# A change to a kernel

A Trainium2 kernel in raw Bass. Each change is traced through the code before it is run; then its result is given, and at the end why.

## The inputs

From the reference program:

~~~python
kernel_name = 'mk_adaln_d1_jaxref_r4_82917f'
_drawn_inputs = setup_inputs
def setup_inputs(seed: int=0):
    np.random.seed(seed)
    _w = jnp.asarray
    def _L0_attn_setup():
        import jax, jax.numpy as jnp
        import numpy as np
        B, S, DIN, DIM = (1, 1024, 256, 256)
        NH, NKV = (16, 4)
        HD = DIM // NH
        GS = NH // NKV
        key = jax.random.key(seed)
        ks = jax.random.split(key, 5)
        def w(k, shape, fan_in):
            return jax.random.normal(k, shape, jnp.float32) * fan_in ** (-0.5)
        return {'x': jax.random.normal(ks[0], (B, S, DIN), jnp.float32), 'wq': w(ks[1], (DIM, DIN), DIN), 'wk': w(ks[2], (NKV * HD, DIN), DIN), 'wv': w(ks[3], (NKV * HD, DIN), DIN), 'wo': w(ks[4], (DIM, DIM), DIM)}
    _L0_attn_in = _L0_attn_setup()
    def _L0_ffn_setup():
        import jax, jax.numpy as jnp
        import numpy as np
        HIDDEN = 256
        INTER = 1024
        key = jax.random.key(seed)
        k1, k2, k3, k4, k5 = jax.random.split(key, 5)
        hidden_states = jax.random.normal(k1, (4, 512, HIDDEN), dtype=jnp.float32)
        W1 = jax.random.normal(k2, (HIDDEN, INTER), dtype=jnp.float32) * (1.0 / np.sqrt(HIDDEN))
        b1 = jax.random.normal(k3, (INTER,), dtype=jnp.float32) * 0.02
        W2 = jax.random.normal(k4, (INTER, HIDDEN), dtype=jnp.float32) * (1.0 / np.sqrt(INTER))
        b2 = jax.random.normal(k5, (HIDDEN,), dtype=jnp.float32) * 0.02
        return {'hidden_states': hidden_states, 'W1': W1, 'b1': b1, 'W2': W2, 'b2': b2}
    _L0_ffn_in = _L0_ffn_setup()
    _L0_c = _w((lambda *s: np.random.randn(*s).astype(np.float32) * 0.05)(2, 256))
    _L0_wmod = _w((lambda *s: np.random.randn(*s).astype(np.float32) * 0.05)(256, 6 * 256) * 256 ** (-0.5))
    _d = {'L0_attn_x': _L0_attn_in['x'], 'L0_attn_wq': _L0_attn_in['wq'], 'L0_attn_wk': _L0_attn_in['wk'], 'L0_attn_wv': _L0_attn_in['wv'], 'L0_attn_wo': _L0_attn_in['wo'], 'L0_ffn_W1': _L0_ffn_in['W1'], 'L0_ffn_b1': _L0_ffn_in['b1'], 'L0_ffn_W2': _L0_ffn_in['W2'], 'L0_ffn_b2': _L0_ffn_in['b2'], 'L0_c': _L0_c, 'L0_wmod': _L0_wmod}
    _x0 = _d['L0_attn_x']
    _d['L0_attn_x'] = jax.random.normal(jax.random.fold_in(jax.random.key(seed), 1), (2, 2048, 256), dtype=_x0.dtype)
    del _x0
    return _d
def setup_inputs(seed=0):
    import zlib
    import numpy as np
    out = dict(_drawn_inputs(seed))
    spreads = {}
    factors = {'L0_ffn_b1': 8.0, 'L0_ffn_b2': 8.0}
    for name, (base, spread) in spreads.items():
        noise = np.random.default_rng([zlib.crc32(name.encode()), seed]).standard_normal(out[name].shape)
        drawn = base * np.exp(spread * noise) if base else spread * noise
        out[name] = jnp.asarray(drawn.astype(out[name].dtype))
    for name, factor in factors.items():
        out[name] = (out[name] * factor).astype(out[name].dtype)
    return out
~~~

## The kernel

This version passes the check below. Parts that the changes do not touch are left out, as marked.

~~~python
from contextlib import ExitStack
import numpy as np
import concourse.bass as bass
from concourse import mybir
F32 = mybir.dt.float32
BF16 = mybir.dt.bfloat16
ACT = mybir.ActivationFunctionType
ALU = mybir.AluOpType
AX_X = mybir.AxisListType.X
B, S, D = 2, 2048, 256
HEADS, GROUPS, HD = 16, 4, 16
GH = HEADS // GROUPS
INTER = 1024
EPS = 1e-5
SCALE = float(HD) ** -0.5
P = 128
CHUNK = 512
CT = CHUNK // P
CHUNKS = S // CHUNK
TILES = S // P
DH = D // P
MT = INTER // P
HALF_HEADS = HEADS // DH
Q_PARTS = (0, 0, 0, 1, 1, 2)
K_PARTS = (0, 1, 2, 0, 1, 0)
ROWS = len(Q_PARTS) * HD
SHIFT_ROWS = ROWS + 2
VW = 32
CREDIT = 2
BEGUN = 1
DMA = 16
NEG = -3.0e38
BANKS = 8
MISC = 7
SCORE_BANKS = (0, 1, 2, 3)
MAX_BANKS = (4, 5)
OUT_BANK = 6
def make_plan():
    def maxima(c, g):
        return [("max", c, g, m, i, k) for m in range(GH) for i in range(CT) for k in range(c + 1)]
    def project(c):
        first = [("fill", "xT", c, n) for n in range(DH)]
        return first, [("fill", "q", c, n) for n in range(DH)] + [("fill", "kv", c, 0), ("fill", "v", c, 0)]
    def feed(c):
        wo = [("fill", "ctxT", c, n) for n in range(DH)] + [("fill", "wo", c, n) for n in range(CT // 2)]
        up = [("fill", "hT", c, n) for n in range(DH)] + [("fill", "up", c, n) for n in range(MT)]
        down = [("fill", "down", c, n) for n in range(CT * 2)]
        return wo, up, down
    plan = []
    first, second = project(0)
    plan += [("ln1", 0), ("fill", "mod", 0, 0), ("xn1", 0)] + first + second + [("fill", "mod", 0, 1)]
    plan += maxima(0, 0) + [("maxrows", 0, 0), ("scale",)]
    rounds = [(c, g) for c in range(CHUNKS) for g in range(GROUPS)]
    units = [(c, g, j) for c, g in rounds for j in range(CT * (c + 1))]
    start = {r: units.index((*r, 0)) for r in rounds}
    at = {n: [] for n in range(len(units))}
    for n, (c, g) in enumerate(rounds):
        length = CT * (c + 1)
        pieces = []
        if n:
            pieces.append(("fill", "oT", *rounds[n - 1]))
        if c + 1 < CHUNKS:
            first, second = project(c + 1)
            if g == 0:
                pieces += [("ln1", c + 1)] + pieces[:0]
                pieces.append(("xn1", c + 1))
                pieces += first
            elif g == 1:
                pieces += second
        if c:
            wo, up, down = feed(c - 1)
            if g == 0:
                pieces += wo[:3]
            elif g == 1:
                pieces += wo[3:] + [("ln2", c - 1), ("xn2", c - 1)] + up[:4]
            elif g == 2:
                pieces += up[4:]
            else:
                pieces += down
        for k, piece in enumerate(pieces):
            at[start[(c, g)] + k * length // len(pieces)].append(piece)
    for n in range(1, len(rounds)):
        a, z = max(0, start[rounds[n - 1]] - 2), start[rounds[n]] - 2
        steps = maxima(*rounds[n])
        for k, step in enumerate(steps):
            at[a + k * (z - a) // len(steps)].append(step)
        at[z].append(("maxrows", *rounds[n]))
    for n, unit in enumerate(units):
        plan.append(("unit", *unit))
        plan += at[n]
    wo, up, down = feed(CHUNKS - 1)
    plan += [("last", *units[-1]), ("fill", "oT", *rounds[-1])] + wo
    plan += [("ln2", CHUNKS - 1), ("xn2", CHUNKS - 1)] + up + down
    return plan
def number(plan):
    first = next(n for n, s in enumerate(plan) if s[0] == "unit")
    last = next(n for n, s in enumerate(plan) if s[0] == "last")
    fills, uses = {}, [0] * BANKS
    ring, at = (MISC,) + SCORE_BANKS, 0
    for n, step in enumerate(plan):
        if step[0] != "fill":
            continue
        if step[1] == "down" and step[3] % 4:
            fills[step] = fills[(*step[:3], step[3] - 1)]
            continue
        if first < n < last:
            bank = MISC
        else:
            bank, at = ring[at % len(ring)], at + 1
        fills[step] = (len(set(fills.values())), bank, uses[bank])
        uses[bank] += 1
    return fills, uses
def adaln_block(nc, x, w_q, w_kv, w_o, w_up, b_up, w_down, b_down, cond, w_mod, out):
    plan = make_plan()
    fills, uses = number(plan)
    N_FILLS = len(set(fills.values()))
    N_UNITS = sum(s[0] == "unit" for s in plan)
    N_MAX = sum(s[0] in ("max", "maxrows") for s in plan)
    N_ROUNDS = CHUNKS * GROUPS
    unit_no = {s[1:]: n for n, s in enumerate(s for s in plan if s[0] == "unit")}
    max_no = {s: n for n, s in enumerate(s for s in plan if s[0] in ("max", "maxrows"))}
    diag_no = {u: n for n, u in enumerate(u for u in unit_no if u[2] >= CT * u[0])}
    N_DIAG = len(diag_no)
    assert N_MAX % 2 == 0
    with ExitStack() as ctx:
        def sb(name, shape, dt=F32):
            return ctx.enter_context(nc.sbuf_tensor(name, shape, dt))
        def sem(name):
            return ctx.enter_context(nc.semaphore(name))
        psum = ctx.enter_context(nc.psum_tensor("psum", [P, BANKS, CHUNK], F32))
        wq = sb("wq", [P, DH, D])
        wkv = sb("wkv", [P, DH, P])
        wo = sb("wo", [P, DH, D])
        wup = sb("wup", [P, DH, INTER])
# ... lines 135 to 138 left out
        wo_g = sb("wo_g", [P, DH, D])
# ... lines 140 to 146 left out
        mod = sb("mod", [P, 4 * DH])
        gate = sb("gate", [P, 2 * D])
# ... lines 149 to 154 left out
        xs = sb("xs", [P, CHUNKS, CT, D])
# ... lines 156 to 160 left out
        hT = sb("hT", [P, DH, CHUNK])
# ... lines 162 to 164 left out
        q_stack = sb("q_stack", [P, 2, HEADS, CHUNK], BF16)
        k_stack = sb("k_stack", [P, GROUPS, S], BF16)
        values = sb("values", [P, TILES, GROUPS, VW])
# ... lines 168 to 172 left out
        probs = sb("probs", [P, 2, GH, CHUNK])
# ... lines 174 to 176 left out
        ctxT = sb("ctxT", [P, DH, CHUNK])
        relu = sb("relu", [P, MT, CHUNK])
# ... lines 179 to 185 left out
        s_out = [sem(f"out_stored{c}") for c in range(CHUNKS)]
        s_fill = sem("fill_ready")
        s_drained = [sem(f"bank_drained{n}") for n in range(BANKS)]
        s_max_ready = sem("max_scores_ready")
        s_max_free = sem("max_scores_free")
        s_neg = sem("neg_max_steps")
        s_scores = sem("scores_ready")
        s_exp = sem("exp_done")
        s_masked = sem("masked")
        s_pv = sem("values_done")
# ... lines 196 to 216 left out
        STACK_DMAS = len(Q_PARTS) * (DH + 1)
        def bank_of(step):
            return fills[step][1]
        def score_bank(pair):
            return psum[:, 2 * pair:2 * pair + 2, :]
        def unit_columns(c, j):
            return max(0, j - CT * c) * P
        def slices(m, n=P):
            return slice(m * n, (m + 1) * n)
        def fills_before(step):
            return len({fills[s] for s in plan[:plan.index(step)] if s[0] == "fill"})
        def shape_oT(bank):
            return psum[:, bank, :].rearrange("p (i m v) -> p i m v", i=CT, m=GH)
        norms = [s for s in plan if s[0] in ("ln1", "ln2")]
        xns = [s for s in plan if s[0] in ("xn1", "xn2")]
        N_LN = len(norms)
        splits = [(c, n) for c in range(CHUNKS) for n in range(DH + 1)]
        N_SPLIT = len(splits)
        def wait_drained(eng, b, step):
            _, bank, k = fills[step]
            eng.wait_ge(s_drained[bank], b * uses[bank] + k + 1 + BEGUN)
        def wait_filled(eng, b, step):
            eng.wait_ge(s_fill, b * N_FILLS + fills[step][0] + 1 + BEGUN)
        block = ctx.enter_context(nc.Block())
        def wait_apart(eng, semaphore, value):
            eng.wait_ge(semaphore, value)
            eng.sem_inc(s_apart, 1)
        @block.sync
        def _(sp):
# ... lines 246 to 253 left out
            with sp.Fori(0, B) as b:
# ... lines 255 to 258 left out
                for step in plan:
                    kind = step[0]
                    if kind == "fill" and step[1] in ("q", "kv"):
                        _, what, c, n = step
# ... lines 263 to 276 left out
                    elif kind == "fill" and step[1] == "down" and step[3] % 4 == 3:
                        _, _, c, n = step
                        wait_drained(sp, b, step)
                        sp.dma_start(out[bass.ds(b, 1), slices(2 * c + n // 4, CHUNK // 2), :]
                                     .rearrange("a (t p) d -> p (a t) d", p=P),
                                     xs[:, c, slices(n // 4, 2), :]).then_inc(s_out[c], 16)
# ... lines 283 to 285 left out
        def _(pool):
# ... lines 287 to 297 left out
            with pool.Fori(0, B) as b:
                for step in plan:
# ... lines 300 to 323 left out
                    elif kind == "fill" and step[1] in ("q", "kv"):
                        _, what, c, n = step
                        n = n if what == "q" else DH
                        k = splits.index((c, n))
                        _, bank, k_bank = fills[step]
                        wait_apart(pool, s_drained[bank], b * uses[bank] + k_bank + 1 + BEGUN)
                        nc.gpsimd.tensor_copy(part[1][:, n, :], rest[:, n, :]).then_inc(s_mid, 1)
                        pool.wait_ge(s_mid, b * N_SPLIT + k + 1)
                        nc.gpsimd.tensor_tensor(part[2][:, n, :], rest[:, n, :], part[1][:, n, :],
                                                ALU.subtract).then_inc(s_lo, 1)
                    elif kind == "unit" and step[1:] in diag_no:
                        u, first = unit_no[step[1:]], unit_columns(step[1], step[3])
                        for pair in range(2):
                            wait_apart(pool, s_exp, b * 2 * N_UNITS + 2 * u + pair + 1 + CREDIT)
                            p = probs[:, u % 2, slices(pair, 2), first:first + P]
                            nc.gpsimd.affine_select(out=p, in_=p, compare_op=ALU.is_ge, fill=0.0, base=0,
                                                    pattern=[[0, 2], [1, P]],
                                                    channel_multiplier=-1).then_inc(s_masked, 1)
        @block.scalar
        def _(act):
# ... lines 344 to 350 left out
            with act.Fori(0, B) as b:
                for step in plan:
                    kind = step[0]
                    if kind == "unit":
                        _, c, g, j = step
                        u, first = unit_no[(c, g, j)], unit_columns(c, j)
                        for pair in range(2):
                            act.wait_ge(s_scores, b * 2 * N_UNITS + 2 * u + pair + 1)
                            nc.scalar.activation(probs[:, u % 2, slices(pair, 2), first:],
                                                 score_bank(pair)[:, :, first:], ACT.Exp,
                                                 scale=SCALE).then_inc(s_exp, 1)
                    if kind == "last" or (kind == "unit" and j == 0 and u > 0):
                        n = N_ROUNDS if kind == "last" else GROUPS * c + g
                        act.wait_ge(s_pv, b * N_ROUNDS + n)
                        nc.scalar.activation(o_sb[:], psum[:, OUT_BANK, :], ACT.Copy).then_inc(s_o, 1)
                    if kind != "fill":
                        continue
                    _, what, c, n = step
# ... lines 369 to 392 left out
        def _(dve):
# ... lines 394 to 404 left out
            with dve.Fori(0, B) as b:
                dve.wait_ge(s_fill, b * N_FILLS + BEGUN)
                nc.vector.tensor_copy(silu_rep[:], silu[:, :, bass.ds(b, 1)].to_broadcast([P, DH, P])).then_inc(s_rep, 1)
                for step in plan:
                    kind = step[0]
                    if kind == "max":
# ... lines 411 to 417 left out
                        else:
                            wide = (i + 1) * P
                            wait_apart(dve, s_max_ready, b * N_MAX + n + 1)
                            nc.vector.tensor_tensor_reduce(scratch[:, n % 2, 0:wide], psum[:, bank, 0:wide],
                                                           causal[:, CHUNK - wide:], 1.0, NEG, ALU.add, ALU.max,
                                                           to).then_inc(s_max_free, 1)
                    elif kind == "maxrows":
                        _, c, g = step
                        n, r = max_no[step], GROUPS * c + g
                        dve.wait_ge(s_max_free, b * N_MAX + n + CREDIT)
# ... lines 428 to 434 left out
                        dve.wait_ge(s_negrow, (b * N_ROUNDS + r) * DMA + DMA)
                        dve.wait_ge(s_max_ready, b * N_MAX + n + 1)
                        nc.vector.tensor_copy(neg_rows[:], psum[:].bitcast(BF16)[0:2 * GH * CT, MAX_BANKS[n % 2], 0:P])\
                            .then_inc(s_max_free, 1)
# ... lines 439 to 453 left out
                    elif kind in ("xn1", "xn2"):
# ... lines 455 to 457 left out
                        for i in range(CT):
                            last = nc.vector.tensor_scalar(xn[:, i, :], xs[:, c, i, :], mv[:, i, 0:1],
                                                           rstd[:, i:i + 1], ALU.subtract, ALU.mult)
                        last.then_inc(s_xn, 1)
                    if kind != "fill":
                        continue
                    _, what, c, n = step
                    bank = bank_of(step)
                    done = s_drained[bank]
                    if what == "mod" and n == 0:
# ... lines 468 to 474 left out
                    elif what == "mod":
# ... lines 476 to 499 left out
                    elif what == "oT":
# ... lines 501 to 505 left out
                        nc.vector.tensor_tensor(ctx_tok[:, :, n, :].rearrange("p i (m d) -> p i m d", m=GH),
                                                o[:, :, :, 0:HD],
                                                inv_sum[:].unsqueeze(3).to_broadcast([P, CT, GH, HD]),
                                                ALU.mult).then_inc(done, 1)
                    elif what == "wo" or (what == "down" and n % 4 == 3):
                        if what == "down":
                            n = n // 4
                            dve.wait_ge(s_bias, b * CHUNKS + c + 1)
                        wait_filled(dve, b, step)
                        to = xs[:, c, slices(n, 2), :]
# ... lines 516 to 518 left out
        def _(pe):
# ... lines 520 to 522 left out
            def values_of(b, u, c, g, j):
                first = unit_columns(c, j)
                if j == 0:
                    pe.wait_ge(s_o, b * N_ROUNDS + GROUPS * c + g + BEGUN)
                    wait_drained(pe, b, ("fill", "v", c, 0))
                pe.wait_ge(s_exp, b * 2 * N_UNITS + 2 * u + 2 + CREDIT)
                if (c, g, j) in diag_no:
                    pe.wait_ge(s_masked, b * 2 * N_DIAG + 2 * diag_no[(c, g, j)] + 2)
                ends = j == CT * (c + 1) - 1
                for m in range(GH):
                    last = nc.tensor.matmul(psum[slices(m, VW), OUT_BANK, first:], values[:, j, g, :],
                                            probs[:, u % 2, m, first:], start=(j == 0), stop=ends,
                                            skip_group_check=True)
                if ends:
                    last.then_inc(s_pv, 1)
            with pe.Fori(0, B) as b:
                before = None
                for step in plan:
                    kind = step[0]
                    if kind == "unit":
                        _, c, g, j = step
                        u, first = unit_no[(c, g, j)], unit_columns(c, j)
                        if u == 0:
                            for s in plan[:plan.index(step)]:
                                if s[0] == "fill" and bank_of(s) in SCORE_BANKS:
                                    wait_drained(pe, b, s)
                        if j == 0:
                            pe.wait_ge(s_negrow, (b * N_ROUNDS + GROUPS * c + g + 1) * DMA + DMA)
                        for pair in range(2):
                            pe.wait_ge(s_exp, b * 2 * N_UNITS + 2 * u + pair - 1 + CREDIT)
                            for h in range(2 * pair, 2 * pair + 2):
                                last = nc.tensor.matmul(psum[:, SCORE_BANKS[h], first:],
                                                        k_stack[0:SHIFT_ROWS, g, slices(j)],
                                                        q_stack[0:SHIFT_ROWS, c % 2, GH * g + h, first:],
                                                        start=True, stop=True)
                            last.then_inc(s_scores, 1)
                        if before:
                            values_of(b, *before)
                        before = (u, c, g, j)
                    elif kind == "last":
                        values_of(b, *before)
# ... lines 564 to 584 left out
                    _, what, c, n = step
                    _, bank, k_bank = fills[step]
                    to = psum[:, bank, :]
                    if not (what == "down" and n % 4):
                        pe.wait_ge(s_drained[bank], b * uses[bank] + k_bank + BEGUN)
                    if what == "mod" and n == 0:
                        pe.wait_ge(s_rep, b + 1)
                        for col, (which, half) in enumerate((w, h) for w in (0, 1, 3, 4) for h in range(DH)):
                            for k in range(DH):
# ... lines 594 to 596 left out
                    elif what == "mod":
# ... lines 598 to 606 left out
                    elif what in ("q", "kv"):
                        for k in range(DH):
                            if n == 0:
                                wait_drained(pe, b, ("fill", "xT", c, k))
                            w = wq[:, k, slices(n)] if what == "q" else wkv[:, k, :]
                            last = nc.tensor.matmul(to, w, hT[:, k, :], start=(k == 0), stop=(k == DH - 1))
# ... lines 613 to 627 left out
                    elif what == "wo":
                        pe.wait_ge(s_scaled, 3 * b + 3 + BEGUN)
                        for i in range(2):
                            for k in range(DH):
                                wait_drained(pe, b, ("fill", "ctxT", c, k))
                                last = nc.tensor.matmul(to[:, slices(i, D)], ctxT[:, k, slices(2 * n + i)],
                                                        wo_g[:, k, :], start=(k == 0), stop=(k == DH - 1))
                    elif what == "up":
                        for k in range(DH):
                            if n == 0:
                                wait_drained(pe, b, ("fill", "hT", c, k))
                            last = nc.tensor.matmul(to, wup[:, k, slices(n)], hT[:, k, :],
                                                    start=(k == 0), stop=(k == DH - 1))
                    elif what == "down":
                        i, half = n % 4 // 2, n % 2
                        for k in range(half * MT // 2, (half + 1) * MT // 2):
                            if n < 2:
                                wait_drained(pe, b, ("fill", "up", c, k))
                            last = nc.tensor.matmul(to[:, slices(i, D)], relu[:, k, slices(2 * (n // 4) + i)],
                                                    wdown_g[:, k, :], start=(k == 0), stop=(k == MT - 1))
                    if not (what == "down" and n % 4 < 3):
                        last.then_inc(s_fill, 1)
def kernel(L0_attn_x, L0_attn_wq, L0_attn_wk, L0_attn_wv, L0_attn_wo, L0_ffn_W1, L0_ffn_b1, L0_ffn_W2, L0_ffn_b2,
           L0_c, L0_wmod):
    import concourse.bacc as bacc
    from concourse.bass_utils import run_bass_kernel_spmd
    def by_channel(w, heads):
        return w.reshape(heads, HD, D).transpose(1, 0, 2).reshape(heads * HD, D)
    wq = np.asarray(L0_attn_wq).reshape(DH, HALF_HEADS * HD, D)
    w_q = np.concatenate([by_channel(w, HALF_HEADS) for w in wq], 0).T
    w_kv = np.concatenate([np.asarray(L0_attn_wv), by_channel(np.asarray(L0_attn_wk), GROUPS)], 0).T
    arrays = {
        "x": np.asarray(L0_attn_x), "w_q": w_q, "w_kv": w_kv, "w_o": np.asarray(L0_attn_wo).T,
        "w_up": np.asarray(L0_ffn_W1), "b_up": np.asarray(L0_ffn_b1).reshape(MT, P).T,
        "w_down": np.asarray(L0_ffn_W2), "b_down": np.asarray(L0_ffn_b2),
        "cond": np.asarray(L0_c).T, "w_mod": np.asarray(L0_wmod),
    }
    arrays = {name: np.ascontiguousarray(a) for name, a in arrays.items()}
    nc = bacc.Bacc("TRN2", target_bir_lowering=False, num_devices=1)
    args = [nc.dram_tensor(name, a.shape, mybir.dt.from_np(a.dtype), kind="ExternalInput").ap()
            for name, a in arrays.items()]
    out = nc.dram_tensor("out", (B, S, D), F32, kind="ExternalOutput").ap()
    adaln_block(nc, *args, out)
    r = run_bass_kernel_spmd(nc, [arrays], core_ids=[0])
    return r.results[0]["out"]
~~~

## The check

Each version is built for the chip and then run in the instruction-level simulator with its race detector on. The run must end, and the outputs must be finite and agree with the reference within bounds. A version can fail by a data race, a semaphore race, a deadlock, NaN or inf, wrong values, a read of memory that it has not written, or a refusal by the build. The simulator fills memory that was never written with NaN and refuses most reads of bytes that still belong to an earlier tile.

## Change 1, to the kernel above

~~~diff
--- before.py
+++ after.py
@@ -35,93 +35,89 @@
 SCORE_BANKS = (0, 1, 2, 3)
 MAX_BANKS = (4, 5)
 OUT_BANK = 6
+PIECES = {"q": DH, "kv": DH, "wo": 2, "up": DH, "down": MT}
 def make_plan():
+    def fill(what, c, count):
+        return [("fill", what, c, n, p) for n in range(count) for p in range(PIECES.get(what, 1))]
     def maxima(c, g):
         return [("max", c, g, m, i, k) for m in range(GH) for i in range(CT) for k in range(c + 1)]
     def project(c):
-        first = [("fill", "xT", c, n) for n in range(DH)]
-        return first, [("fill", "q", c, n) for n in range(DH)] + [("fill", "kv", c, 0), ("fill", "v", c, 0)]
-    def feed(c):
-        wo = [("fill", "ctxT", c, n) for n in range(DH)] + [("fill", "wo", c, n) for n in range(CT // 2)]
-        up = [("fill", "hT", c, n) for n in range(DH)] + [("fill", "up", c, n) for n in range(MT)]
-        down = [("fill", "down", c, n) for n in range(CT * 2)]
-        return wo, up, down
-    plan = []
-    first, second = project(0)
-    plan += [("ln1", 0), ("fill", "mod", 0, 0), ("xn1", 0)] + first + second + [("fill", "mod", 0, 1)]
-    plan += maxima(0, 0) + [("maxrows", 0, 0), ("scale",)]
+        return fill("q", c, DH) + fill("kv", c, 1) + fill("v", c, 1)
     rounds = [(c, g) for c in range(CHUNKS) for g in range(GROUPS)]
     units = [(c, g, j) for c, g in rounds for j in range(CT * (c + 1))]
     start = {r: units.index((*r, 0)) for r in rounds}
-    at = {n: [] for n in range(len(units))}
+    placed = []
+    def spread(steps, begin, end):
+        for n, step in enumerate(steps):
+            placed.append((begin + (n + 0.5) * (end - begin) / len(steps), len(placed), step))
+    for u, (c, g, j) in enumerate(units):
+        placed.append((u, len(placed), ("scores", c, g, j, 0)))
+        placed.append((u + 0.5, len(placed), ("scores", c, g, j, 1)))
+        if u + 1 < len(units):
+            placed.append((u + 1.75, len(placed), ("values", c, g, j)))
     for n, (c, g) in enumerate(rounds):
-        length = CT * (c + 1)
+        begin, end = start[(c, g)], start[(c, g)] + CT * (c + 1)
         pieces = []
         if n:
-            pieces.append(("fill", "oT", *rounds[n - 1]))
+            pc, pg = rounds[n - 1]
+            placed.append((begin + 1.3, len(placed), ("fill", "oT", pc, pg, 0)))
         if c + 1 < CHUNKS:
-            first, second = project(c + 1)
             if g == 0:
-                pieces += [("ln1", c + 1)] + pieces[:0]
-                pieces.append(("xn1", c + 1))
-                pieces += first
+                placed.append((begin, len(placed), ("ln1", c + 1)))
+                placed.append((begin + 1, len(placed), ("xn1", c + 1)))
+                pieces += fill("xT", c + 1, DH)
             elif g == 1:
-                pieces += second
+                pieces += project(c + 1)
         if c:
-            wo, up, down = feed(c - 1)
+            before = c - 1
             if g == 0:
-                pieces += wo[:3]
+                pieces += fill("ctxT", before, DH) + fill("wo", before, CT // 2)
             elif g == 1:
-                pieces += wo[3:] + [("ln2", c - 1), ("xn2", c - 1)] + up[:4]
+                placed.append((begin, len(placed), ("ln2", before)))
+                placed.append((begin + 1, len(placed), ("xn2", before)))
+                pieces += fill("hT", before, DH) + fill("up", before, MT)[:MT // 2]
             elif g == 2:
-                pieces += up[4:]
+                pieces += fill("up", before, MT)[MT // 2:]
             else:
-                pieces += down
-        for k, piece in enumerate(pieces):
-            at[start[(c, g)] + k * length // len(pieces)].append(piece)
-    for n in range(1, len(rounds)):
-        a, z = max(0, start[rounds[n - 1]] - 2), start[rounds[n]] - 2
-        steps = maxima(*rounds[n])
-        for k, step in enumerate(steps):
-            at[a + k * (z - a) // len(steps)].append(step)
-        at[z].append(("maxrows", *rounds[n]))
-    for n, unit in enumerate(units):
-        plan.append(("unit", *unit))
-        plan += at[n]
-    wo, up, down = feed(CHUNKS - 1)
-    plan += [("last", *units[-1]), ("fill", "oT", *rounds[-1])] + wo
-    plan += [("ln2", CHUNKS - 1), ("xn2", CHUNKS - 1)] + up + down
-    return plan
-def number(plan):
-    first = next(n for n, s in enumerate(plan) if s[0] == "unit")
-    last = next(n for n, s in enumerate(plan) if s[0] == "last")
-    fills, uses = {}, [0] * BANKS
-    ring, at = (MISC,) + SCORE_BANKS, 0
-    for n, step in enumerate(plan):
-        if step[0] != "fill":
-            continue
-        if step[1] == "down" and step[3] % 4:
-            fills[step] = fills[(*step[:3], step[3] - 1)]
-            continue
-        if first < n < last:
-            bank = MISC
-        else:
-            bank, at = ring[at % len(ring)], at + 1
-        fills[step] = (len(set(fills.values())), bank, uses[bank])
-        uses[bank] += 1
+                pieces += fill("down", before, CT // 2)
+        spread(pieces, begin + (1.5 if g == 0 else 0.2), end)
+        if n + 1 < len(rounds):
+            a, z = max(0, begin - LEAD), end - LEAD
+            spread(maxima(*rounds[n + 1]), a, z)
+            placed.append((z, len(placed), ("negmax", *rounds[n + 1])))
+            placed.append((z + 0.5, len(placed), ("maxrows", *rounds[n + 1])))
+    head = [("ln1", 0)] + fill("mod", 0, 1) + [("xn1", 0)] + fill("xT", 0, DH) + project(0)
+    head += [("fill", "gate", 0, 0, 0)] + maxima(0, 0) + [("negmax", 0, 0), ("maxrows", 0, 0), ("scale",)]
+    end = CHUNKS - 1
+    tail = [("values", *units[-1]), ("fill", "oT", *rounds[-1], 0)] + fill("ctxT", end, DH) + fill("wo", end, CT // 2)
+    tail += [("ln2", end), ("xn2", end)] + fill("hT", end, DH) + fill("up", end, MT) + fill("down", end, CT // 2)
+    return head, [step for _, _, step in sorted(placed)], tail
+LEAD = 2
+def number(head, middle, tail):
+    fills, uses, turn = {}, [0] * BANKS, 0
+    ring = (MISC,) + SCORE_BANKS
+    for steps in (head, middle, tail):
+        for step in steps:
+            if step[0] != "fill" or step[:4] in fills:
+                continue
+            bank = MISC if steps is middle else ring[turn % len(ring)]
+            turn += steps is not middle
+            fills[step[:4]] = (len(fills), bank, uses[bank])
+            uses[bank] += 1
     return fills, uses
 def adaln_block(nc, x, w_q, w_kv, w_o, w_up, b_up, w_down, b_down, cond, w_mod, out):
-    plan = make_plan()
-    fills, uses = number(plan)
-    N_FILLS = len(set(fills.values()))
-    N_UNITS = sum(s[0] == "unit" for s in plan)
-    N_MAX = sum(s[0] in ("max", "maxrows") for s in plan)
+    head, middle, tail = make_plan()
+    plan = head + middle + tail
+    fills, uses = number(head, middle, tail)
+    N_FILLS = len(fills)
     N_ROUNDS = CHUNKS * GROUPS
-    unit_no = {s[1:]: n for n, s in enumerate(s for s in plan if s[0] == "unit")}
+    unit_no = {s[1:]: n for n, s in enumerate(s for s in plan if s[0] == "values")}
+    N_UNITS = len(unit_no)
     max_no = {s: n for n, s in enumerate(s for s in plan if s[0] in ("max", "maxrows"))}
+    N_MAX = len(max_no)
+    assert N_MAX % 2 == 0 and N_UNITS % 2 == 0
     diag_no = {u: n for n, u in enumerate(u for u in unit_no if u[2] >= CT * u[0])}
     N_DIAG = len(diag_no)
-    assert N_MAX % 2 == 0
     with ExitStack() as ctx:
         def sb(name, shape, dt=F32):
             return ctx.enter_context(nc.sbuf_tensor(name, shape, dt))
@@ -215,8 +211,10 @@
         s_apart = sem("waits_standing_alone")
         s_inv = sem("inv_sum_ready")
         STACK_DMAS = len(Q_PARTS) * (DH + 1)
+        def ends(step):
+            return step[4] == PIECES.get(step[1], 1) - 1
         def bank_of(step):
-            return fills[step][1]
+            return fills[step[:4]][1]
         def score_bank(pair):
             return psum[:, 2 * pair:2 * pair + 2, :]
         def unit_columns(c, j):
@@ -224,7 +222,7 @@
         def slices(m, n=P):
             return slice(m * n, (m + 1) * n)
         def fills_before(step):
-            return len({fills[s] for s in plan[:plan.index(step)] if s[0] == "fill"})
+            return len({s[:4] for s in plan[:plan.index(step)] if s[0] == "fill" and ends(s)})
         def shape_oT(bank):
             return psum[:, bank, :].rearrange("p (i m v) -> p i m v", i=CT, m=GH)
         norms = [s for s in plan if s[0] in ("ln1", "ln2")]
@@ -233,10 +231,10 @@
         splits = [(c, n) for c in range(CHUNKS) for n in range(DH + 1)]
         N_SPLIT = len(splits)
         def wait_drained(eng, b, step):
-            _, bank, k = fills[step]
+            _, bank, k = fills[step[:4]]
             eng.wait_ge(s_drained[bank], b * uses[bank] + k + 1 + BEGUN)
         def wait_filled(eng, b, step):
-            eng.wait_ge(s_fill, b * N_FILLS + fills[step][0] + 1 + BEGUN)
+            eng.wait_ge(s_fill, b * N_FILLS + fills[step[:4]][0] + 1 + BEGUN)
         block = ctx.enter_context(nc.Block())
         def wait_apart(eng, semaphore, value):
             eng.wait_ge(semaphore, value)
@@ -258,8 +256,8 @@
                                  .rearrange("a (t p) d -> p (a t) d", p=P)).then_inc(s_x[c], 16)
                 for step in plan:
                     kind = step[0]
-                    if kind == "fill" and step[1] in ("q", "kv"):
-                        _, what, c, n = step
+                    if kind == "fill" and step[1] in ("q", "kv") and ends(step):
+                        _, what, c, n, _ = step
                         n = n if what == "q" else DH
                         sp.wait_ge(s_lo, b * N_SPLIT + splits.index((c, n)) + 1)
                         for r in range(len(Q_PARTS)):
@@ -274,12 +272,12 @@
                         sp.wait_ge(s_max_free, b * N_MAX + max_no[step] + 1 + CREDIT)
                         sp.dma_start(q_stack[ROWS:SHIFT_ROWS, c % 2, slices(g, GH), :],
                                      neg_rows[:]).then_inc(s_negrow, 16)
-                    elif kind == "fill" and step[1] == "down" and step[3] % 4 == 3:
-                        _, _, c, n = step
+                    elif kind == "fill" and step[1] == "down" and ends(step):
+                        _, _, c, n, _ = step
                         wait_drained(sp, b, step)
-                        sp.dma_start(out[bass.ds(b, 1), slices(2 * c + n // 4, CHUNK // 2), :]
+                        sp.dma_start(out[bass.ds(b, 1), slices(2 * c + n, CHUNK // 2), :]
                                      .rearrange("a (t p) d -> p (a t) d", p=P),
-                                     xs[:, c, slices(n // 4, 2), :]).then_inc(s_out[c], 16)
+                                     xs[:, c, slices(n, 2), :]).then_inc(s_out[c], 16)
             for c in range(CHUNKS):
                 sp.wait_ge(s_out[c], 2 * DMA * B + DMA)
         @block.gpsimd
@@ -321,24 +319,24 @@
                         nc.gpsimd.tensor_tensor(wdown_g[:], wdown[:],
                                                 gate[:, D:2 * D].unsqueeze(1).to_broadcast([P, MT, D]),
                                                 ALU.mult).then_inc(s_scaled, 1)
-                    elif kind == "fill" and step[1] in ("q", "kv"):
-                        _, what, c, n = step
+                    elif kind == "fill" and step[1] in ("q", "kv") and ends(step):
+                        _, what, c, n, _ = step
                         n = n if what == "q" else DH
                         k = splits.index((c, n))
-                        _, bank, k_bank = fills[step]
+                        _, bank, k_bank = fills[step[:4]]
                         wait_apart(pool, s_drained[bank], b * uses[bank] + k_bank + 1 + BEGUN)
                         nc.gpsimd.tensor_copy(part[1][:, n, :], rest[:, n, :]).then_inc(s_mid, 1)
                         pool.wait_ge(s_mid, b * N_SPLIT + k + 1)
                         nc.gpsimd.tensor_tensor(part[2][:, n, :], rest[:, n, :], part[1][:, n, :],
                                                 ALU.subtract).then_inc(s_lo, 1)
-                    elif kind == "unit" and step[1:] in diag_no:
-                        u, first = unit_no[step[1:]], unit_columns(step[1], step[3])
-                        for pair in range(2):
-                            wait_apart(pool, s_exp, b * 2 * N_UNITS + 2 * u + pair + 1 + CREDIT)
-                            p = probs[:, u % 2, slices(pair, 2), first:first + P]
-                            nc.gpsimd.affine_select(out=p, in_=p, compare_op=ALU.is_ge, fill=0.0, base=0,
-                                                    pattern=[[0, 2], [1, P]],
-                                                    channel_multiplier=-1).then_inc(s_masked, 1)
+                    elif kind == "scores" and step[1:4] in diag_no:
+                        _, c, g, j, pair = step
+                        u, first = unit_no[(c, g, j)], unit_columns(c, j)
+                        wait_apart(pool, s_exp, b * 2 * N_UNITS + 2 * u + pair + 1 + CREDIT)
+                        p = probs[:, u % 2, slices(pair, 2), first:first + P]
+                        nc.gpsimd.affine_select(out=p, in_=p, compare_op=ALU.is_ge, fill=0.0, base=0,
+                                                pattern=[[0, 2], [1, P]],
+                                                channel_multiplier=-1).then_inc(s_masked, 1)
         @block.scalar
         def _(act):
             act.dma_start(wmod[:], w_mod.rearrange("(k p) n -> p k n", p=P)).then_inc(s_wmod, 16)
@@ -351,21 +349,19 @@
             with act.Fori(0, B) as b:
                 for step in plan:
                     kind = step[0]
-                    if kind == "unit":
-                        _, c, g, j = step
+                    if kind == "scores":
+                        _, c, g, j, pair = step
                         u, first = unit_no[(c, g, j)], unit_columns(c, j)
-                        for pair in range(2):
-                            act.wait_ge(s_scores, b * 2 * N_UNITS + 2 * u + pair + 1)
-                            nc.scalar.activation(probs[:, u % 2, slices(pair, 2), first:],
-                                                 score_bank(pair)[:, :, first:], ACT.Exp,
-                                                 scale=SCALE).then_inc(s_exp, 1)
-                    if kind == "last" or (kind == "unit" and j == 0 and u > 0):
-                        n = N_ROUNDS if kind == "last" else GROUPS * c + g
-                        act.wait_ge(s_pv, b * N_ROUNDS + n)
+                        act.wait_ge(s_scores, b * 2 * N_UNITS + 2 * u + pair + 1)
+                        nc.scalar.activation(probs[:, u % 2, slices(pair, 2), first:],
+                                             score_bank(pair)[:, :, first:], ACT.Exp,
+                                             scale=SCALE).then_inc(s_exp, 1)
+                    elif kind == "values" and step[3] == CT * (step[1] + 1) - 1:
+                        act.wait_ge(s_pv, b * N_ROUNDS + GROUPS * step[1] + step[2] + 1)
                         nc.scalar.activation(o_sb[:], psum[:, OUT_BANK, :], ACT.Copy).then_inc(s_o, 1)
-                    if kind != "fill":
+                    if kind != "fill" or not ends(step):
                         continue
-                    _, what, c, n = step
+                    _, what, c, n, _ = step
                     bank = bank_of(step)
                     src, done = psum[:, bank, :], s_drained[bank]
                     if what in ("xT", "hT"):
@@ -421,10 +417,10 @@
                             nc.vector.tensor_tensor_reduce(scratch[:, n % 2, 0:wide], psum[:, bank, 0:wide],
                                                            causal[:, CHUNK - wide:], 1.0, NEG, ALU.add, ALU.max,
                                                            to).then_inc(s_max_free, 1)
-                    elif kind == "maxrows":
+                    elif kind == "negmax":
                         _, c, g = step
-                        n, r = max_no[step], GROUPS * c + g
-                        dve.wait_ge(s_max_free, b * N_MAX + n + CREDIT)
+                        r = GROUPS * c + g
+                        dve.wait_ge(s_max_free, b * N_MAX + max_no[("max", c, g, GH - 1, CT - 1, c)] + 1 + CREDIT)
                         nc.vector.tensor_reduce(neg_max[:], row_max[:, :, :, 0:c + 1], AX_X, ALU.max,
                                                 negate=True).then_inc(s_neg, 1)
                         dve.wait_ge(s_neg, b * 3 * N_ROUNDS + 3 * r + 1)
@@ -432,6 +428,9 @@
                         dve.wait_ge(s_neg, b * 3 * N_ROUNDS + 3 * r + 2)
                         nc.vector.tensor_tensor(neg_parts[:, 1], neg_max[:], neg_parts[:, 0],
                                                 ALU.subtract).then_inc(s_neg, 1)
+                    elif kind == "maxrows":
+                        _, c, g = step
+                        n, r = max_no[step], GROUPS * c + g
                         dve.wait_ge(s_negrow, (b * N_ROUNDS + r) * DMA + DMA)
                         dve.wait_ge(s_max_ready, b * N_MAX + n + 1)
                         nc.vector.tensor_copy(neg_rows[:], psum[:].bitcast(BF16)[0:2 * GH * CT, MAX_BANKS[n % 2], 0:P])\
@@ -459,12 +458,12 @@
                             last = nc.vector.tensor_scalar(xn[:, i, :], xs[:, c, i, :], mv[:, i, 0:1],
                                                            rstd[:, i:i + 1], ALU.subtract, ALU.mult)
                         last.then_inc(s_xn, 1)
-                    if kind != "fill":
+                    if kind != "fill" or not ends(step):
                         continue
-                    _, what, c, n = step
+                    _, what, c, n, _ = step
                     bank = bank_of(step)
                     done = s_drained[bank]
-                    if what == "mod" and n == 0:
+                    if what == "mod":
                         wait_filled(dve, b, step)
                         to = mod[:].rearrange("p (a s h) -> p a s h", a=2, s=2)
                         of = psum[:, bank, 0:8 * DH].rearrange("p (a s h e) -> p a s h e", a=2, s=2, h=DH)
@@ -472,7 +471,7 @@
                         nc.vector.tensor_scalar(to[:, :, 1, :], of[:, :, 1, :, 0], 1.0, None, ALU.add).then_inc(s_mod, 1)
                         dve.wait_ge(s_mod, 2 * b + 2)
                         dve.sem_inc(done, 1)
-                    elif what == "mod":
+                    elif what == "gate":
                         wait_filled(dve, b, step)
                         dve.wait_ge(s_scaled, 3 * b + BEGUN)
                         nc.vector.tensor_scalar(gate_pos[:], psum[:, bank, :], 0.0, 2.0, ALU.is_ge,
@@ -507,9 +506,8 @@
                                                 o[:, :, :, 0:HD],
                                                 inv_sum[:].unsqueeze(3).to_broadcast([P, CT, GH, HD]),
                                                 ALU.mult).then_inc(done, 1)
-                    elif what == "wo" or (what == "down" and n % 4 == 3):
+                    elif what in ("wo", "down"):
                         if what == "down":
-                            n = n // 4
                             dve.wait_ge(s_bias, b * CHUNKS + c + 1)
                         wait_filled(dve, b, step)
                         to = xs[:, c, slices(n, 2), :]
@@ -528,39 +526,34 @@
                 pe.wait_ge(s_exp, b * 2 * N_UNITS + 2 * u + 2 + CREDIT)
                 if (c, g, j) in diag_no:
                     pe.wait_ge(s_masked, b * 2 * N_DIAG + 2 * diag_no[(c, g, j)] + 2)
-                ends = j == CT * (c + 1) - 1
+                done = j == CT * (c + 1) - 1
                 for m in range(GH):
                     last = nc.tensor.matmul(psum[slices(m, VW), OUT_BANK, first:], values[:, j, g, :],
-                                            probs[:, u % 2, m, first:], start=(j == 0), stop=ends,
+                                            probs[:, u % 2, m, first:], start=(j == 0), stop=done,
                                             skip_group_check=True)
-                if ends:
+                if done:
                     last.then_inc(s_pv, 1)
             with pe.Fori(0, B) as b:
-                before = None
                 for step in plan:
                     kind = step[0]
-                    if kind == "unit":
-                        _, c, g, j = step
+                    if kind == "scores":
+                        _, c, g, j, pair = step
                         u, first = unit_no[(c, g, j)], unit_columns(c, j)
-                        if u == 0:
-                            for s in plan[:plan.index(step)]:
+                        if u == 0 and pair == 0:
+                            for s in head:
                                 if s[0] == "fill" and bank_of(s) in SCORE_BANKS:
                                     wait_drained(pe, b, s)
-                        if j == 0:
+                        if j == 0 and pair == 0:
                             pe.wait_ge(s_negrow, (b * N_ROUNDS + GROUPS * c + g + 1) * DMA + DMA)
-                        for pair in range(2):
-                            pe.wait_ge(s_exp, b * 2 * N_UNITS + 2 * u + pair - 1 + CREDIT)
-                            for h in range(2 * pair, 2 * pair + 2):
-                                last = nc.tensor.matmul(psum[:, SCORE_BANKS[h], first:],
-                                                        k_stack[0:SHIFT_ROWS, g, slices(j)],
-                                                        q_stack[0:SHIFT_ROWS, c % 2, GH * g + h, first:],
-                                                        start=True, stop=True)
-                            last.then_inc(s_scores, 1)
-                        if before:
-                            values_of(b, *before)
-                        before = (u, c, g, j)
-                    elif kind == "last":
-                        values_of(b, *before)
+                        pe.wait_ge(s_exp, b * 2 * N_UNITS + 2 * u + pair - 1 + CREDIT)
+                        for h in range(2 * pair, 2 * pair + 2):
+                            last = nc.tensor.matmul(psum[:, SCORE_BANKS[h], first:],
+                                                    k_stack[0:SHIFT_ROWS, g, slices(j)],
+                                                    q_stack[0:SHIFT_ROWS, c % 2, GH * g + h, first:],
+                                                    start=True, stop=True)
+                        last.then_inc(s_scores, 1)
+                    elif kind == "values":
+                        values_of(b, unit_no[step[1:]], *step[1:])
                     elif kind == "max":
                         _, c, g, m, i, k = step
                         n = max_no[step]
@@ -582,19 +575,19 @@
                                             ident_b[:]).then_inc(s_max_ready, 1)
                     if kind != "fill":
                         continue
-                    _, what, c, n = step
-                    _, bank, k_bank = fills[step]
+                    _, what, c, n, piece = step
+                    _, bank, k_bank = fills[step[:4]]
                     to = psum[:, bank, :]
-                    if not (what == "down" and n % 4):
+                    if piece == 0:
                         pe.wait_ge(s_drained[bank], b * uses[bank] + k_bank + BEGUN)
-                    if what == "mod" and n == 0:
+                    if what == "mod":
                         pe.wait_ge(s_rep, b + 1)
                         for col, (which, half) in enumerate((w, h) for w in (0, 1, 3, 4) for h in range(DH)):
                             for k in range(DH):
                                 last = nc.tensor.matmul(to[:, 2 * col:2 * col + 2],
                                                         wmod[:, k, slices(which * DH + half)],
                                                         silu_rep[:, k, 0:2], start=(k == 0), stop=(k == DH - 1))
-                    elif what == "mod":
+                    elif what == "gate":
                         for col, which in enumerate((2, 5)):
                             for k in range(DH):
                                 last = nc.tensor.matmul(to[:, slices(col, D)], silu_rep[:, k, :],
@@ -605,11 +598,10 @@
                         for i in range(CT):
                             last = nc.tensor.transpose(to[:, slices(i)], xn[:, i, slices(n)], ident[:])
                     elif what in ("q", "kv"):
-                        for k in range(DH):
-                            if n == 0:
-                                wait_drained(pe, b, ("fill", "xT", c, k))
-                            w = wq[:, k, slices(n)] if what == "q" else wkv[:, k, :]
-                            last = nc.tensor.matmul(to, w, hT[:, k, :], start=(k == 0), stop=(k == DH - 1))
+                        if n == 0:
+                            wait_drained(pe, b, ("fill", "xT", c, piece))
+                        w = wq[:, piece, slices(n)] if what == "q" else wkv[:, piece, :]
+                        last = nc.tensor.matmul(to, w, hT[:, piece, :], start=(piece == 0), stop=(piece == DH - 1))
                     elif what == "v":
                         wait_apart(pe, s_vT, b * CHUNKS + c + 1)
                         for i in range(CT):
@@ -627,25 +619,23 @@
                                                        ident[:])
                     elif what == "wo":
                         pe.wait_ge(s_scaled, 3 * b + 3 + BEGUN)
-                        for i in range(2):
-                            for k in range(DH):
-                                wait_drained(pe, b, ("fill", "ctxT", c, k))
-                                last = nc.tensor.matmul(to[:, slices(i, D)], ctxT[:, k, slices(2 * n + i)],
-                                                        wo_g[:, k, :], start=(k == 0), stop=(k == DH - 1))
+                        for k in range(DH):
+                            wait_drained(pe, b, ("fill", "ctxT", c, k))
+                            last = nc.tensor.matmul(to[:, slices(piece, D)], ctxT[:, k, slices(2 * n + piece)],
+                                                    wo_g[:, k, :], start=(k == 0), stop=(k == DH - 1))
                     elif what == "up":
-                        for k in range(DH):
-                            if n == 0:
-                                wait_drained(pe, b, ("fill", "hT", c, k))
-                            last = nc.tensor.matmul(to, wup[:, k, slices(n)], hT[:, k, :],
-                                                    start=(k == 0), stop=(k == DH - 1))
+                        if n == 0:
+                            wait_drained(pe, b, ("fill", "hT", c, piece))
+                        last = nc.tensor.matmul(to, wup[:, piece, slices(n)], hT[:, piece, :],
+                                                start=(piece == 0), stop=(piece == DH - 1))
                     elif what == "down":
-                        i, half = n % 4 // 2, n % 2
-                        for k in range(half * MT // 2, (half + 1) * MT // 2):
-                            if n < 2:
+                        i, quarter = divmod(piece, MT // 2)
+                        for k in range(2 * quarter, 2 * quarter + 2):
+                            if n == i == 0:
                                 wait_drained(pe, b, ("fill", "up", c, k))
-                            last = nc.tensor.matmul(to[:, slices(i, D)], relu[:, k, slices(2 * (n // 4) + i)],
+                            last = nc.tensor.matmul(to[:, slices(i, D)], relu[:, k, slices(2 * n + i)],
                                                     wdown_g[:, k, :], start=(k == 0), stop=(k == MT - 1))
-                    if not (what == "down" and n % 4 < 3):
+                    if ends(step):
                         last.then_inc(s_fill, 1)
 def kernel(L0_attn_x, L0_attn_wq, L0_attn_wk, L0_attn_wv, L0_attn_wo, L0_ffn_W1, L0_ffn_b1, L0_ffn_W2, L0_ffn_b2,
            L0_c, L0_wmod):
~~~

### Trace

1. The diff, in order.
   - `PIECES` and `fill()` turn fills into 5-tuples with a piece index.
   - `make_plan` places steps at fractional positions and sorts them. `oT` is placed alone at `begin + 1.3`, and the other fills go through `spread`. `negmax` is split from `maxrows`, and "unit"/"last" become "scores"/"values".
   - `number` keys fills by `step[:4]`: all middle fills take bank 7 (`MISC`), head and tail fills take the ring of five banks.
   - Counters become `N_FILLS = len(fills)`, with `N_UNITS` and `N_MAX` from dictionaries.
   - `bank_of`, `fills_before`, `wait_drained` and `wait_filled` use `[:4]`.
   - SP: q/kv stacking and the `down` store run at the final piece only.
   - GpSimd: the mask runs per pair.
   - ScalarE: exp runs per pair, and the `o_sb` copy sits at a round's last "values".
   - VectorE: `negmax` is split out, "gate" is renamed, and `down` uses n directly.
   - PE: scores run per pair, values at their own step, and matmul groups piece by piece. The drain wait applies only at piece 0 and `s_fill` only at the last piece.

2. Order of scores and values. Unit u has scores at u and u+0.5, and values(u) at u+1.75. The first trips read s0.0, s0.5, s1.0, s1.5, v0, s2.0, s2.5, v1. Does values(u) still follow scores(u+1)? Yes, as in the old `before` chain. The pair wait is `2 * u + pair - 1 + CREDIT`: 1 for u=0 pair 0, 2 for pair 1, 3 for u=1 pair 0, which needs one exp beyond the initial 2, and that exp was the reader of the same score banks. The sequence is the old one. The last unit (159) has its values at the head of `tail`.

3. The `o_sb` copy. ScalarE waits `s_pv >= b * N_ROUNDS + GROUPS * c + g + 1`. For round 0 that is 1, at step values(0,0,3), position 4.75, after both exps of unit 4. PE's values(0,1,0) at 5.75 waits `s_o` at 1 + BEGUN, which this copy supplies. `oT` at 5.3 comes after the copy's plan step. No cycle arises here.

4. `negmax` against the next round's maxima. Round 0 has z = 2, so negmax(0,1) sits at 2 and maxrows(0,1) at 2.5. Round 1's `spread` begins at a = 2, spacing 0.25, so maxima for (0,2) land at 2.125 and 2.375, between the two. Could they overwrite `row_max` while `negmax` reads it? `dve.wait_ge(s_neg, b * 3 * N_ROUNDS + 3 * r + 1)` stands after the reduce, so its read has finished before the next max step. The wait before the reduce names the round's last maximum, `max_no[("max", c, g, GH - 1, CT - 1, c)] + 1 + CREDIT`, not maxrows minus one, so the interleaving does not disturb it. `max_no` follows plan order on every engine, so banks 4 and 5 still alternate. `neg_parts` is rewritten only after VectorE's previous `maxrows`, which waited for PE's transpose. This place holds.

5. Counts. Units are 16+32+48+64 = 160, even. Maxima are 16·4·(1+2+3+4) = 640, plus 16 maxrows = 656, even. Both asserts pass. `up` has 8·2 = 16 pieces, and `[:MT // 2]` takes 4, that is up 0 and up 1 whole, so that cut falls on a fill boundary. `down` has `CT // 2` = 2 fills of 8 pieces. With `divmod(piece, 4)`, pieces 0 to 3 give i = 0 and k = 0..7, pieces 4 to 7 give i = 1: every product is formed once.

6. Shared `hT`. xT(c+1) is in g=0, q/kv(c+1) comes first in g=1, then hT(c-1), then `up` through g=2. `hT` is rewritten only after a fill that PE issues behind the q/kv reads. The Trainium skill's TensorE page states that matmuls start and complete in program order, so `s_fill` for the later fill covers those reads.

7. Fills cut into pieces share bank 7 in the middle. Can another fill start between two pieces of one fill? Within one `pieces` list, no, since the order is kept. `oT` is outside the list, at begin + 1.3, and has to be compared with the spread positions `begin + 0.2 + (n + 0.5) * (L - 0.2) / N`.
   - Round (0,1): L=4, N=7, spacing 0.543. Pieces at 0.47 and 1.01, next at 1.56. Two q pieces precede `oT`, a whole fill. Clear.
   - Round (1,0): `spread` starts at 1.5, after `oT`. Clear.
   - Round (1,1): N = 7+2+4 = 13, spacing 0.6. Pieces at 0.5 and 1.1, then 1.7. A whole q fill. Clear.
   - Round (1,2): N = 12, spacing 0.65. Pieces at 0.525 and 1.175, then 1.825. A whole `up` fill. Clear.
   - Round (1,3): begin = 16+24 = 40, L=8, N = 16, spacing 0.4875. Down pieces at 40.44, 40.93 and 41.42. `oT` for (1,2) is at 41.3, between pieces 1 and 2 of an eight-piece fill.

8. What PE does there. `number` gives down(0, n=0) bank 7 with use count k, then oT(1,2) bank 7 with k+1. PE passes `wait_ge(s_drained[7], b * uses + k + BEGUN)` and issues down pieces 0 and 1. `s_fill` is not incremented, because `if ends(step)` needs piece 7. Next comes `oT` piece 0: `if piece == 0: pe.wait_ge(s_drained[bank], b * uses[bank] + k_bank + BEGUN)` with k_bank = k+1. At b=0 it wants k+2, while `s_drained[7]` holds k+1.

9. Who could supply the missing increment? Only the drain of down(0,0). VectorE runs it under `what in ("wo", "down")`, behind `wait_filled(dve, b, step)`, which needs `s_fill` at that fill's number + 1. That increment is attached to down piece 7, later in PE's own stream than the blocked wait. No other fill in bank 7 is open, and `BEGUN` was already counted. PE waits for VectorE, and VectorE waits for a PE instruction behind the wait. The cycle depends on no timing.

10. Other rounds, briefly. In (2,1), L=12, N=13, spacing 0.908: pieces at 0.65 and 1.56, so `oT` splits q 0 after one piece. In (2,3), spacing 0.7375: 0.57 and 1.31, so one `down` piece precedes `oT`. The same stop recurs there but is never reached.

11. Weighing. The score, maximum, `hT` and counting changes hold on the printed lines. The split fill in round (1,3) of the first batch blocks PE on every schedule; rounds before it have `oT` on a fill boundary. The forecast is a hang with PE at the `s_drained[7]` wait of `oT`.

Verdict before the run: it deadlocks (chance of passing: 3 in 100).

### Result

The version deadlocked.

~~~text
DeadlockException: Deadlock detected!
simulate(): machine quiescent with 8 timeline(s) still parked — deadlock:
  Core 0: ACT waits for PE, PE waits for ACT.
  The program has branches, so an instruction said to be still to come may never run.
  Core 0: ACT is stuck at I-1717 (Activation, kernel.py:356): scores_ready (Sem126) is 83 and must be >= 84. PE I-6760 (Matmult, kernel.py:550) adds 1 on each pass of its loop, and PE is stuck in that loop at I-8629; 319 more instructions would add to it.
  Core 0: PE is stuck at I-8629 (EventSemaphore, just before kernel.py:613): bank_drained7 (Sem122) is 35 and must be >= 36. ACT I-1262 (Activation, kernel.py:371) adds 1 on each pass of its loop, and ACT is stuck in that loop at I-1717; 85 more instructions would add to it.
  Core 0: SP is stuck at I-228 (DMACopy, kernel.py:278): bank_drained7 (Sem122) is 35 and must be >= 36. ACT I-1262 (Activation, kernel.py:371) adds 1 on each pass of its loop, and ACT is stuck in that loop at I-1717; 85 more instructions would add to it.
  Core 0: PL is stuck at I-771 (EventSemaphore, just before kernel.py:337): exp_done (Sem127) is 85 and must be >= 91. ACT I-1241 (Activation, kernel.py:356) adds 1 on each pass of its loop, and ACT is stuck in that loop at I-1717; 319 more instructions would add to it.
  Core 0: DVE is stuck at I-4307 (Reciprocal, kernel.py:503): fill_ready (Sem114) is 41 and must be >= 43. PE I-6595 (Matmult, kernel.p
~~~

## Trying a fix

Steps 7 to 9 found this. PE's `bank_drained7` (35, needs 36) is `oT(1,2)` waiting for `down(0,0)`; VectorE's `fill_ready` (41, needs 43) is that same `oT`. The printed ACT cycle is secondary. `spread` must begin after `begin + 1.3` in every round.

~~~diff
--- before.py
+++ after.py
@@ -81,5 +81,5 @@
             else:
                 pieces += fill("down", before, CT // 2)
-        spread(pieces, begin + (1.5 if g == 0 else 0.2), end)
+        spread(pieces, begin + 1.5, end)
         if n + 1 < len(rounds):
             a, z = max(0, begin - LEAD), end - LEAD
~~~

Every spread piece now sorts after `oT` at `begin + 1.3` and before the round's end, so no other fill opens inside a fill cut into pieces, in rounds (2,1), (2,2), (2,3), (3,2) and (3,3) too. Fill and bank counts keep their totals, and `xn2` still precedes `hT`. The later chunks, the tail and the second batch have not yet run, so a hidden race there is the remaining risk; the printed waits make it small. Chance of passing: 88 in 100.

The patched version passed the check.

The pass confirms that, with every spread piece after `oT`, the later rounds, the tail and the second batch run clean in the simulator; the patched version was not run on a chip. The patch cures the fault and keeps the cut fills. It gives up pieces early in rounds with `g > 0`. "must begin after `begin + 1.3` in every round" is too strong: in (0,1), (1,1) and (1,2) `oT` already fell on a fill boundary.

## Why change 1 failed

The rule comes from the code: a fill in a shared bank has to be issued whole before PE meets the drain wait of the next fill in that bank, because `if ends(step)` raises `s_fill` only at the last piece. Before the change, `oT` was first in the one list that also held the `down` pieces, so order was kept. By the code's waits a chip would hang as well (not run).

The trace in hindsight. The forecast before the run was right, and steps 7 to 9 decided it. Step 9 leaves `BEGUN` out of the `s_fill` wait: by `wait_filled` the first batch wants the fill's number + 2, that is 42 for `down(0,0)`, and the cycle is the same. VectorE stood at the 43 of `oT(1,2)`, which it meets first. Step 10 lists (2,1) and (2,3); by the same arithmetic `oT` also falls inside an open fill in (2,2), (3,2) and (3,3), none of them reached. The message settles that the score, maximum and copy order of steps 2 to 4 ran without a stop as far as unit 41. Later rounds and the second batch of the failing version were not run; in the patched version they ran and passed.

To carry over. When fills of one shared bank are cut into pieces and merged with other steps, here by fractional position, check for each round whether another fill of that bank lands between a fill's first and last piece, since its drain wait then precedes the increment it needs.
